# A change to a kernel

A Trainium2 kernel in Tile. Each change is traced through the code before it is run; then its result is given, and at the end why.

## The inputs

From the reference program:

~~~python
kernel_name = 'mk_gnn_resnorm_d4_gnn_r8_44db38'
~~~

The reference program's inputs, by name, type and shape:

~~~text
x: float32 [6250, 128]
src: int32 [100000]
dst: int32 [100000]
edge_attr_128: float32 [100000, 128]
edge_type_3: int32 [100000]
edge_weight: float32 [100000]
L0_gnn_u: float32 [64, 128]
L0_gnn_W0: float32 [128, 384]
L0_gnn_b0: float32 [128]
L0_gnn_W1: float32 [128, 128]
L0_gnn_b1: float32 [128]
L0_gnn_W2: float32 [128, 128]
L0_gnn_b2: float32 [128]
L0_gnn_g0: float32 [128]
L0_gnn_bt0: float32 [128]
L0_gnn_g1: float32 [128]
L0_gnn_bt1: float32 [128]
L0_gnn_g2: float32 [128]
L0_gnn_bt2: float32 [128]
L1_gnn_W: float32 [128, 128]
L1_gnn_b: float32 [128]
L2_gnn_Wmsg: float32 [3, 256, 128]
L2_gnn_bmsg: float32 [3, 128]
L2_gnn_Wupd: float32 [256, 128]
L2_gnn_bupd: float32 [128]
L2_gnn_gamma: float32 [128]
L2_gnn_beta: float32 [128]
L3_gnn_W: float32 [128, 128]
L3_gnn_b: float32 [128]
L3_gnn_gamma: float32 [128]
L3_gnn_beta: float32 [128]
~~~

## The kernel

This version passes the check below. Parts that the changes do not touch are left out, as marked.

~~~python
import math
from contextlib import ExitStack
import concourse.bass as bass
import concourse.tile as tile
from concourse import mybir
from concourse._compat import with_exitstack
from concourse.masks import make_identity
F32 = mybir.dt.float32
F16 = mybir.dt.float16
BF16 = mybir.dt.bfloat16
I32 = mybir.dt.int32
AF = mybir.ActivationFunctionType
OP = mybir.AluOpType
AX = mybir.AxisListType
N, E, D = 6250, 100000, 128
NW = 49
NP = NW * 128
NB = 13
CH = E // 128
ET = E - CH * 128
UN = 11
# ... lines 22 to 28 stand in the diff
X1, X2, X3 = 3840, 2304, 2816
TW = 640.0
# ... lines 31 to 36 stand in the diff
    q = min(max(q, 0.0), 1.0)
    return N * q * q + sg * 2.0 * N * q * math.sqrt(q * (1.0 - q) / E)
def window(c0, c1, sg=6.0, pad=3):
    lo = int(math.floor(quant(128.0 * c0 / E, -sg))) - pad
    hi = int(math.ceil(quant(128.0 * c1 / E, sg))) + pad + 1
    return max(lo, 0), min(hi, NP)
WIN = [window(c, c + 1) for c in range(NCH)]
WINB = [window(CB * b, CB * b + CB, 5.0) for b in range(NBD)]
def cols(x, k):
    return min(512, x - 512 * k)
def blocks(x):
    return (x + 511) // 512
def pairs(x, k):
    r = []
    for b in range(NBD):
        x0, x1 = max(WINB[b][0], 512 * k), min(WINB[b][1], 512 * k + 512, x)
        if x0 < x1:
            r.append((b, x0, x1))
    return r
# ... lines 56 to 62 stand in the diff
    return 128 * (r + 1) <= n - 4.5 * math.sqrt(n)
def ready_band(ratio, r):
    for b in range(NBD):
        if need(E / N * 128.0 * ratio * (b + 1) / NBD, r):
            return b
    return NBD - 1
LEVB = [ready_band(1.0, r) for r in range(NLEV)]
LEV48 = 15
LEVB48 = [ready_band(106.0 / 128.0, r) for r in range(LEV48)]
GROUPS = [([0], 0), ([1], 0), ([2, 3], 0), ([4, 5, 6], 0), (list(range(8)), 1), ([7, 8, 9, 10], 0),
          (list(range(11, NLEV)), 0), (list(range(8, LEV48)), 1)]
SPILL = (("six", 1, I32), ("yix", 1, I32), ("dh", 1, F16), ("dl", 1, F32), ("wt", 1, F32), ("sta", 5, F16))
class Gnn:
    def __init__(self, ctx, tc, a, out):
        self.ctx, self.tc, self.nc, self.a, self.out = ctx, tc, tc.nc, a, out
        self.const = ctx.enter_context(tc.tile_pool(name="const", bufs=1))
        self.dram = ctx.enter_context(tc.tile_pool(name="dram", bufs=1, space=bass.MemoryType.DRAM))
    def setup(self):
        nc, tc, a = self.nc, self.tc, self.a
        c = self.const
        self.ident = c.tile([128, 128], F32, name="ident")
        make_identity(nc, self.ident)
        self.ones = c.tile([1, 128], F32, name="ones")
        nc.vector.memset(self.ones, 1.0)
        ws = ExitStack()
        wt = ws.enter_context(tc.tile_pool(name="wtmp", bufs=1))
        def load(name, src, shape, pool=c):
            t = pool.tile(shape, F32, name=name)
            nc.scalar.dma_start(t, src)
            return t
        def col(name, src):
            return load(name, src.rearrange("(d o) -> d o", o=1), [128, 1])
        def row(name, src):
            return load(name, src.rearrange("(o d) -> o d", o=1), [1, 128])
        def brow(name, src):
            return load(name, bass.AP(tensor=src.tensor, offset=src.offset, ap=[[0, 128], [1, 128]]), [128, 128])
        w0 = load("w0", a["L0_gnn_W0"], [128, 384], wt)
        w1 = load("w1", a["L0_gnn_W1"], [128, 128], wt)
        w2 = load("w2", a["L0_gnn_W2"], [128, 128], wt)
# ... lines 102 to 116 left out
        with tc.tile_pool(name="wps", bufs=2, space=bass.MemoryType.PSUM) as ps:
# ... lines 118 to 123 left out
            self.w0a = tr("w0a", w0[:, 0:128])
            self.w0b = tr("w0b", w0[:, 128:256])
            w0c = tr("w0c", w0[:, 256:384], wt)
            self.w12 = [tr("w1t", w1), tr("w2t", w2)]
# ... lines 128 to 135 left out
            for t in range(3):
                for k, dst in ((0, self.m2[:, t, :]), (1, self.p2[:, 1 + t, :])):
# ... lines 138 to 140 left out
                    nc.scalar.copy(dst, p)
# ... lines 142 to 170 left out
    def transpose_block(self, ps, wk, b, bufs=2, x=None):
# ... lines 172 to 181 left out
    def bcast(self, p, col, b):
        for j in range(min(4, NW - 4 * b)):
            self.nc.tensor.transpose(p[:, 128 * j:128 * j + 128],
                                     col[:, 4 * b + j:4 * b + j + 1].to_broadcast([128, 128]), self.ident)
    def bn_fold(self, wk, h, g, bt):
# ... lines 187 to 192 left out
        sc = wk.tile([128, 2], F32, name="bnc")
        nc.vector.tensor_scalar(sc[:, 0:1], mv[:, 1:2], EPS, None, op0=OP.add)
        nc.scalar.activation(sc[:, 0:1], sc[:, 0:1], AF.Sqrt)
        nc.vector.reciprocal(sc[:, 0:1], sc[:, 0:1])
        nc.vector.tensor_mul(sc[:, 0:1], sc[:, 0:1], g)
        nc.vector.tensor_mul(sc[:, 1:2], mv[:, 0:1], sc[:, 0:1])
        nc.vector.tensor_sub(sc[:, 1:2], bt, sc[:, 1:2])
        return sc
    def ln(self, wk, dst, y, k):
# ... lines 202 to 212 left out
        for j in range(k):
            nc.vector.tensor_scalar(dst[:, j, :], y[:, j, :], mv[:, j, 0:1], r[:, j:j + 1], op0=OP.subtract, op1=OP.mult)
    def rows_ap(self, d, b, k):
        return d[512 * b:512 * b + 128 * k].rearrange("(j p) d -> p j d", p=128)
    def stats_block(self, wk, b):
# ... lines 218 to 223 left out
        nc.vector.tensor_mul(f4[:, :, 0:3], st[:, :, 1:4], st[:, :, 5:6].to_broadcast([128, k, 3]))
# ... lines 225 to 236 left out
    def node_l0(self, vt, done, h=None, xsrc=None):
        nc, tc = self.nc, self.tc
        with tc.tile_pool(name="n0p", bufs=2, space=bass.MemoryType.PSUM) as ps, tc.tile_pool(name="n0w", bufs=2) as wk, \
# ... lines 240 to 250 left out
            for l in range(2):
                sc = self.bn_fold(wk, h, self.l0g[l], self.l0t[l])
                ws = wk.tile([128, 128], F32, name="n0ws", bufs=1)
                nc.vector.tensor_scalar(ws, self.w12[l], sc[:, 0:1], None, op0=OP.mult)
                p = ps.tile([128, 512], F32, name="n0")
                nc.tensor.matmul(p[:, 0:1], self.w12[l], sc[:, 1:2], start=True, stop=True)
# ... lines 257 to 264 left out
            sc = self.bn_fold(wk, h, self.l0g[2], self.l0t[2])
            self.finish_bn(ps, wk, h, sc, done, xsrc)
    def finish_bn(self, ps, wk, h, sc, done, xsrc=None):
        nc = self.nc
        dg = wk.tile([128, 128], F32, name="fbd", bufs=1)
        nc.vector.tensor_scalar(dg, self.ident, sc[:, 0:1], None, op0=OP.mult)
        p = ps.tile([128, 512], F32, name="fbp")
        nc.tensor.transpose(p[0:1, 0:128], sc[:, 1:2], self.ident)
# ... lines 273 to 286 left out
    def node_l1(self, ps, wk, b, agg, sc):
# ... lines 288 to 293 left out
        for j in range(k):
            nc.scalar.activation(y[:, j, :], q[:, j, :], AF.Copy, scale=self.st[:, 4 * b + j, sc:sc + 1])
# ... lines 296 to 306 left out
    def node_l2(self, ps, wk, b, agg, sc):
# ... lines 308 to 313 left out
        for j in range(k):
            nc.scalar.activation(y[:, j, :], q[:, j, :], AF.Copy, scale=self.st[:, 4 * b + j, sc:sc + 1])
        with tc.issue_after(last.ins):
# ... lines 317 to 322 left out
            for j in range(k):
                s = slice(128 * j, 128 * j + 128)
                p = ps.tile([128, 4, 128], F32, name="n2a")
                nc.tensor.matmul(p, xt[:, s], self.p2, start=True, stop=False, skip_group_check=True)
                nc.tensor.matmul(p[:, 0, :], ft[:, s], self.b2, start=False, stop=True, skip_group_check=True)
# ... lines 328 to 332 left out
        gb = self.l2gam[:, None, :].to_broadcast([128, k, 128])
        bb = self.l2bet[:, None, :].to_broadcast([128, k, 128])
# ... lines 335 to 340 left out
    def store_x3(self, z, b, k, d):
        nc = self.nc
        for j in range(k):
            nc.scalar.activation(z[:, j, :], self.xn[:, 4 * b + j, :], AF.Copy, scale=self.st[:, 4 * b + j, 6:7])
# ... lines 345 to 357 left out
    def finish_l3(self, h):
        nc, tc = self.nc, self.tc
        with tc.tile_pool(name="f3p", bufs=2, space=bass.MemoryType.PSUM) as ps, tc.tile_pool(name="f3w", bufs=2) as wk:
            sc = self.bn_fold(wk, h, self.l3g, self.l3t)
            def done(ps, wk, b, k):
                if b < NB - 1:
                    nc.sync.dma_start(self.rows_ap(self.out, b, k), self.xn[:, 4 * b:4 * b + k, :])
                else:
                    nc.sync.dma_start(self.out[512 * b:N], self.xn[0:N - 512 * b, 4 * b, :])
            self.finish_bn(ps, wk, h, sc, done)
    def token(self, i):
        self.tok.append(i.ins)
    def pace(self, i):
        k = int(self.npace * PACE)
        self.npace += 1
        if k < len(self.tok):
            self.tc.add_manual_dep(i.ins, self.tok[k].name, NOSYNC, reason="pace")
    def check(self, wk, v, bound, op):
        nc = self.nc
        p, f = v.shape
        t = wk.tile([128, 128], F32, name="ck")
        if isinstance(bound, float):
            nc.vector.tensor_scalar(t[:p, :f], v, bound, None, op0=op)
        else:
            nc.vector.tensor_tensor(t[:p, :f], v, bound, op=op)
        nc.vector.tensor_reduce(self.bad[:p, self.nbad:self.nbad + 1], t[:p, :f], axis=AX.X, op=OP.max)
        self.nbad += 1
    def front(self, sc):
        nc, tc, a, c = self.nc, self.tc, self.a, self.fc
        ident = self.ident
        self.idh = sc.tile([128, 128], F16, name="idh")
        nc.vector.tensor_copy(self.idh, ident)
        pi = c.tile([128, 3], I32, name="pi")
        nc.gpsimd.iota(pi[:, 0:1], pattern=[[0, 1]], base=0, channel_multiplier=1)
        nc.vector.tensor_scalar(pi[:, 1:2], pi[:, 0:1], 4, None, op0=OP.arith_shift_right)
        nc.vector.tensor_scalar(pi[:, 2:3], pi[:, 0:1], 15, None, op0=OP.bitwise_and)
        pf = c.tile([128, 3], F32, name="pf")
# ... lines 395 to 403 stand in the diff
        nc.vector.tensor_copy(self.iop, self.io[:, :, None].to_broadcast([128, 648, 2]))
        self.iof = c.tile([128, 176], F32, name="iof")
        nc.vector.tensor_copy(self.iof, self.io[:, 0:176])
        self.U = sc.tile([128, 128], F16, name="U")
        nc.vector.tensor_scalar(self.U, self.io[:, 0:128], pf[:, 0:1], None, op0=OP.is_gt)
        self.sel = sc.tile([128, 67], F16, name="sel")
        nc.vector.memset(self.sel, 0.0)
        nc.vector.memset(self.sel[:, 33:34], 1.0)
        self.ones16 = c.tile([128, 1], F16, name="ones16")
        nc.vector.memset(self.ones16, 1.0)
        self.ones32 = c.tile([128, 1], F32, name="ones32")
        nc.vector.memset(self.ones32, 1.0)
        self.zero16 = c.tile([128, 512], F16, name="zero16")
        nc.vector.memset(self.zero16, 0.0)
        self.wsb = sc.tile([NW, 1], F32, name="wsb")
        nc.vector.tensor_scalar(self.wsb, pf[0:NW, 0:1], float(LROW), None, op0=OP.mult)
        self.lst = self.dram.tile([NW * LROW, 1], I32, name="lst")
        self.base = c.tile([NW, NBD + 1], F32, name="base")
        nc.vector.memset(self.base[:, 0:1], 0.0)
        self.cntb = c.tile([NW, NBD], F32, name="cntb")
        self.thr = c.tile([NW, NBD + 1], F32, name="thr")
        nc.scalar.dma_start(self.thr, a["const"][4 * NCH:4 * NCH + NW * (NBD + 1)].rearrange("(w b) -> w b", w=NW))
        self.ws = sc.tile([128, NCH], F16, name="ws")
        self.V = sc.tile([128, NCH // 2, 2, 2], F16, name="V")
        self.VD = sc.tile([128, B1 * CB // 2, 3, 2], F16, name="VD")
        self.spill = {n: self.dram.tile([128, NCH, k], dt, name="sp" + n) for n, k, dt in SPILL}
        k1i = sc.tile([128, 3, CB], I32, name="k1i")
        nc.gpsimd.iota(k1i, pattern=[[0, 3], [8, CB]], base=0, channel_multiplier=0)
# ... lines 432 to 441 stand in the diff
        r0 = 102 * g
        R = min(102, NCH - r0)
        t = wk.tile([128, 6, 128], I32, name="ld", bufs=1)
        f = wk.tile([128, 6, 128], F32, name="ldf", bufs=1)
        wf = wk.tile([128, 128], F32, name="ldw", bufs=1)
        win = wk.tile([128, 4, 102], F32, name="win", bufs=1)
        nc.sync.dma_start(win[:, :, 0:R], bass.AP(tensor=a["const"].tensor, offset=a["const"].offset + r0,
                                                  ap=[[0, 128], [NCH, 4], [1, R]]))
        full = R if g < 7 else R - 1
        if g == 7:
            nc.vector.memset(t[:R, 0:2, :], NW * 128)
            nc.vector.memset(t[:R, 2:3, :], 0)
            nc.vector.memset(wf[:R], 0.0)
        for dst, nm in ((t[:, 0, :], "src"), (t[:, 1, :], "dst"), (t[:, 2, :], "edge_type_3"), (wf, "edge_weight")):
            nc.sync.dma_start(dst[:full], a[nm][r0 * 128:(r0 + full) * 128].rearrange("(r p) -> r p", p=128))
            if g == 7:
                nc.sync.dma_start(dst[full:R, 0:ET], a[nm][(r0 + full) * 128:E].rearrange("(r p) -> r p", p=ET))
        nc.vector.tensor_scalar(t[:R, 3, :], t[:R, 0, :], 7, None, op0=OP.arith_shift_right)
        nc.vector.tensor_scalar(t[:R, 4, :], t[:R, 0, :], 127, None, op0=OP.bitwise_and)
        nc.vector.tensor_copy(f[:R, 0:5], t[:R, 0:5, :])
        nc.vector.tensor_scalar(f[:R, 0], f[:R, 0], float(NP - 1), None, op0=OP.min)
        nc.vector.scalar_tensor_tensor(f[:R, 5], f[:R, 2], float(NP), f[:R, 0], op0=OP.mult, op1=OP.add)
        pa = ps.tile([128, 512], F32, name="fr", bufs=1)
        pb = ps.tile([128, 512], F32, name="bk", bufs=1)
        def tr(p, q, src):
            o = p[:, 102 * q:102 * q + R]
            nc.tensor.transpose(o, src, ident[:R, :R])
            return o
        def pr(x):
            return x.rearrange("p (c i) -> p c i", i=2)
        sl = slice(r0, r0 + R)
        tw, tp, ts, ty6 = tr(pa, 0, f[:R, 3, :]), tr(pa, 1, f[:R, 4, :]), tr(pa, 2, f[:R, 0, :]), tr(pa, 3, f[:R, 5, :])
        pd, ty, pw = tr(pb, 0, f[:R, 1, :]), tr(pb, 1, f[:R, 2, :]), tr(pb, 2, wf[:R, :])
        Vv = self.V.rearrange("p c v i -> p v c i")[:, :, r0 // 2:(r0 + R) // 2, :]
# ... lines 476 to 488 left out
            self.check(wk, v, 0.0, OP.is_lt)
            self.check(wk, v, win[0:n, q, c0:c1], OP.is_ge)
        both(dl[:, 0:full], 1, 128, 0, full)
        nd = min(R, B1 * CB - r0)
        if nd > 0:
            both(db[:, :nd], 3, 128, 0, nd)
        if g == 7:
            both(dl[0:ET, full:R], 1, ET, full, R)
        for q in range(3):
            nc.vector.tensor_scalar(sta[:, 0:R, q], ty, float(q), None, op0=OP.is_equal)
        nc.scalar.copy(one["wt"][:, 0:R], pw)
        nc.scalar.activation(sta[:, 0:R, 3], pw, AF.Copy, scale=SWT)
        nc.vector.scalar_tensor_tensor(sta[:, 0:R, 4], pw, SWT, sta[:, 0:R, 3], op0=OP.mult, op1=OP.subtract)
        for n, k, dt in SPILL:
            nc.sync.dma_start(self.spill[n][:, sl, :], o[n][:, 0:R, :])
        if nd > 0:
            Dv = self.VD.rearrange("p c v i -> p v c i")[:, :, r0 // 2:(r0 + nd) // 2, :]
            nc.vector.tensor_scalar(db[:, :nd], db[:, :nd], 0.0, TW - 1.0, op0=OP.max, op1=OP.min)
            nc.vector.scalar_tensor_tensor(Dv[:, 0], pr(ty[:, :nd]), TW, pr(db[:, :nd]), op0=OP.mult, op1=OP.add)
            nc.vector.tensor_scalar(Dv[:, 0], Dv[:, 0], 1.0, None, op0=OP.add)
            nc.scalar.copy(Dv[:, 1], pr(sta[:, 0:nd, 3]))
            nc.scalar.copy(Dv[:, 2], pr(sta[:, 0:nd, 4]))
    def sort_to(self, n, w, ps):
        while self.nsort < n:
            while self.ngrp < min(8, (self.nsort + 3) // 3 + (0 if self.nsort < 2 else 1)):
                self.front_group(self.ngrp, w, ps)
                self.ngrp += 1
            nxt = self.sort_front(self.nsort, w, ps) if self.nsort < NBD else None
            if self.pend is not None:
                self.sort_back(*self.pend)
            self.pend = nxt
            self.nsort += 1
    def sort_front(self, b, w, ps):
        nc = self.nc
# ... lines 523 to 529 stand in the diff
            nc.tensor.matmul(T[0:CB, 0:NW], self.sel[:, 33 - cc:67 - cc], oh[:, cc // 2, :, cc % 2],
                             start=(cc == 0), stop=(cc == CB - 1))
        Ts = w.tile([CB, NW], F16, name="Ts")
        nc.scalar.copy(Ts, T[0:CB, 0:NW])
        cp = fr[:, 64:128]
        nc.tensor.matmul(cp[0:CB, 0:NW], self.U[0:CB, 0:CB], Ts, start=True, stop=True)
        Cs = w.tile([CB, NW], F16, name="Cs")
        nc.scalar.copy(Cs, cp[0:CB, 0:NW])
        cn = fr[:, 128:192]
        nc.tensor.matmul(cn[0:NW, 0:1], Ts, self.ones16[0:CB], start=True, stop=True)
        nc.vector.tensor_copy(self.cntb[:, b:b + 1], cn[0:NW, 0:1])
        nc.vector.tensor_add(self.base[:, b + 1:b + 2], self.base[:, b:b + 1], self.cntb[:, b:b + 1])
        ixf = w.tile([NW, 1], F32, name="ixf")
        nc.vector.scalar_tensor_tensor(ixf, self.base[:, b:b + 1], float(LROW - 128), self.wsb, op0=OP.min, op1=OP.add)
        ix = w.tile([NW, 1], I32, name="ix")
        nc.vector.tensor_copy(ix, ixf)
        prod = w.tile([128, 17, NW, 2], F16, name="prod", bufs=2)
        for q in range(4):
            k = min(5, 17 - 5 * q)
            S = ps.tile([128, 5, NW, 2], F32, name="S")
            nc.tensor.matmul(S[:, 0:k], self.U, oh[:, 5 * q:5 * q + k], start=True, stop=False, skip_group_check=True)
            for j in range(2 * k):
                nc.tensor.matmul(S[:, j // 2, :, j % 2], self.idh[0:CB, 10 * q + j:10 * q + j + 1].to_broadcast([CB, 128]), Cs, start=False,
                                 stop=(j == 2 * k - 1), skip_group_check=True)
            self.token(nc.vector.tensor_mul(prod[:, 5 * q:5 * q + k], oh[:, 5 * q:5 * q + k], S[:, 0:k]))
        sp = fr[:, 192:256]
        for j in range(NW):
            nc.tensor.matmul(sp[:, 0:CB], self.idh, prod[:, :, j, :], start=(j == 0), stop=(j == NW - 1))
        sl = w.tile([128, CB // 2, 2], F16, name="sl")
        nc.scalar.copy(sl.rearrange("p a b -> p (a b)"), sp[:, 0:CB])
        return b, w, ps, oh, sl, ix
    def sort_back(self, b, w, ps, oh, sl, ix):
        nc = self.nc
        NV = 5 if b < B1 else 2
        ce = ps.tile([128, 512], F32, name="bk", bufs=1)
        for h0 in range(0, CB // 2, 6):
            h1 = min(CB // 2, h0 + 6)
            n = h1 - h0
            os = w.tile([128, 6, 128, 2], F16, name="os", bufs=2)
            self.token(nc.vector.tensor_tensor(os[:, 0:n], self.iop[:, None, 0:128, :].to_broadcast([128, n, 128, 2]),
                                               sl[:, h0:h1, None, :].to_broadcast([128, n, 128, 2]), op=OP.is_equal))
            pv = w.tile([128, 6, 5, NW, 2], F16, name="pv", bufs=2)
            for v in range(NV):
                src = self.V[:, :, v] if v < 2 else self.VD[:, :, v - 2]
                self.token(nc.vector.tensor_tensor(pv[:, 0:n, v], oh[:, h0:h1],
                                                   src[:, 17 * b + h0:17 * b + h1, None, :].to_broadcast([128, n, NW, 2]),
                                                   op=OP.mult))
            for cc in range(2 * h0, 2 * h1):
                nc.tensor.matmul(ce[:, 0:NV * NW], os[:, cc // 2 - h0, :, cc % 2], pv[:, cc // 2 - h0, 0:NV, :, cc % 2],
                                 start=(cc == 0), stop=(cc == CB - 1))
        cs = w.tile([128, NV, NW], F32, name="cs")
        nc.scalar.copy(cs.rearrange("p a b -> p (a b)"), ce[:, 0:NV * NW])
        if b < B1:
            cl = self.cell[:, b]
            i2 = w.tile([128, 2, NW], I32, name="i2")
# ... lines 585 to 601 left out
        self.token(nc.vector.tensor_add(L[:, 0], L[:, 0], L[:, 1]))
        lp = ce[:, 256:384]
        nc.tensor.transpose(lp[0:NW, 0:128], L[:, 0], self.ident)
        li = w.tile([NW, 128], I32, name="li")
        self.token(nc.vector.tensor_copy(li, lp[0:NW, 0:128]))
        nc.gpsimd.indirect_dma_start(out=self.lst, out_offset=bass.IndirectOffsetOnAxis(ap=ix[:, 0:1], axis=0),
                                     in_=li, in_offset=None)
    def load_level(self, r, w, ps, w48=None):
        nc = self.nc
        n = NW - 1 if w48 is None else w48
        li = w.tile([NW, 128], I32, name="lvi", bufs=3)
        if w48 is None:
            src = self.lst.rearrange("(w l) o -> w (l o)", l=LROW)[0:n, 128 * r:128 * r + 128]
        else:
            o = (NW - 1) * LROW + 128 * r
            src = self.lst[o:o + 128 * n].rearrange("(r l) o -> r (l o)", l=128)
# ... lines 618 to 622 left out
        Li = w.tile([128, 3, NW], I32, name="lvL")
# ... lines 624 to 627 left out
        nc.vector.tensor_scalar(f[:, 0:n], Li[:, 1, 0:n], 0.0, 1000.0, op0=OP.is_equal, op1=OP.mult)
# ... lines 629 to 632 left out
    def l0_group(self, first_group, rs, wss, w, ps):
        nc, a = self.nc, self.a
        for t0 in range(0, len(wss), 3):
# ... lines 636 to 638 left out
            for j in range(k):
                ws = wss[t0 + j]
                oh = {}
                for q in range(0, len(rs), 4):
                    n = len(rs[q:q + 4])
                    o = w.tile([128, 4, 128], F32, name="goh", bufs=2)
                    nc.vector.tensor_tensor(o[:, 0:n], self.iof[:, None, 0:128].to_broadcast([128, n, 128]),
                                            self.slv[:, ws, rs[q]:rs[q] + n, None].to_broadcast([128, n, 128]), op=OP.is_equal)
                    for i in range(n):
                        r = rs[q] + i
                        g = self.G[:, self.ng % NG]
# ... lines 650 to 652 left out
                        nc.tensor.matmul(acc[:, j, 0:129], o[:, i], g[:, 0:129], start=first, stop=(r == rs[-1]),
                                         skip_group_check=True)
# ... lines 655 to 660 left out
    def l0(self, h1, srt):
        nc, tc = self.nc, self.tc
        with tc.tile_pool(name="gat", bufs=2) as w, tc.tile_pool(name="srp", bufs=2, space=bass.MemoryType.PSUM) as ps:
# ... lines 664 to 667 left out
            for rs, last in GROUPS:
                nb = (LEVB48 if last else LEVB)[rs[-1]]
                self.sort_to(nb + 2, sw, ps)
# ... lines 671 to 675 left out
                self.sort_to(min(NBD + 1, nb + 2 + LEAD), sw, ps)
                self.l0_group(last not in seen, rs, [NW - 1] if last else list(range(NW - 1)), w, ps)
                seen.add(last)
                if self.nsort == NBD + 1 and srt is not None:
# ... lines 680 to 682 left out
                    self.hl1 = hp.tile([128, NW, 2, 128], F16, name="hl1")
                    for n, k, dt in SPILL:
                        t = hp.tile([128, NCH, k], dt, name="l" + n)
                        nc.sync.dma_start(t, self.spill[n])
                        setattr(self, n, t if k > 1 else t.rearrange("p c k -> p (c k)"))
                    self.z3 = self.hl1.rearrange("p a b c -> p (a b c)").bitcast(F32).rearrange("p (a c) -> p a c", c=128)
            self.check(w, self.cntb, 128.0, OP.is_gt)
            self.check(w, self.base[:, 1:NBD + 1], self.thr[:, 0:NBD], OP.is_lt)
            self.check(w, self.base[:, NBD:NBD + 1], self.thr[:, NBD:NBD + 1], OP.is_gt)
    def mlp(self):
        nc = self.nc
        rc = self.rc
        nc.vector.tensor_scalar(rc, self.S[:, :, 128], 1.0, None, op0=OP.max)
        nc.vector.reciprocal(rc, rc)
        def vt(ps, wk, b):
            k = min(4, NW - 4 * b)
            p = ps.tile([128, 512], F32, name="vtp", bufs=1)
            for j in range(k):
                v = wk.tile([128, 128], F32, name="ve", bufs=1)
                nc.vector.tensor_scalar(v, self.S[:, 4 * b + j, 0:128], rc[:, 4 * b + j:4 * b + j + 1], None, op0=OP.mult)
                nc.tensor.transpose(p[:, 128 * j:128 * j + 128], v, self.ident)
            t = wk.tile([128, 512], F32, name="vtt", bufs=1)
            nc.vector.tensor_copy(t[:, 0:128 * k], p[:, 0:128 * k])
            return t[:, 0:128 * k]
        def done(ps, wk, b, k):
            self.store_hl(self.hl1, self.t1d, b, k)
        self.node_l0(vt, done, h=self.flat, xsrc=self.x_block)
    def store_hl(self, hl, d, b, k):
        nc = self.nc
        x = self.xn[:, 4 * b:4 * b + k, :]
        t = hl[:, 4 * b:4 * b + k]
        nc.scalar.activation(t[:, :, 0, :], x, AF.Copy, scale=SX)
        nc.vector.scalar_tensor_tensor(t[:, :, 1, :], x, SX, t[:, :, 0, :], op0=OP.mult, op1=OP.subtract)
        if d is not None:
            nc.sync.dma_start(self.rows_ap(d, b, k), t.rearrange("p j h d -> p j (h d)"))
# ... lines 718 to 776 stand in the diff
        if nm == "e":
            return [self.celle[:, b]]
        return [self.cell[:, b, 2], self.cell[:, b, 3]]
    def head_stats(self, ps, wk):
        nc = self.nc
        self.hblk = [b for b in range(NB) if 512 * b + 512 <= X1]
        for b in self.hblk:
            sta = ps.tile([128, 512], F32, name="lsta", bufs=1)
            nc.tensor.matmul(sta, self.zero16[:, 0:128], self.zero16, start=True, stop=False, skip_group_check=True)
            cs = [c for c in range(NCH) if touch(c, b)]
            for i in range(0, len(cs), 2):
                self.stat_chunks(wk, sta, b, cs[i:i + 2])
            self.take_stats(ps, wk, b, sta)
    def hot2(self, wk, cs):
        nc = self.nc
        w = max(WIN[c][1] - WIN[c][0] for c in cs)
        o = wk.tile([128, 176, 2], F16, name="o2", bufs=4)
        n = len(cs)
        nc.vector.tensor_tensor(o[:, 0:w, 0:n], self.iop[:, 0:w, 0:n],
                                self.dh[:, None, cs[0]:cs[0] + n].to_broadcast([128, w, n]), op=OP.is_equal)
        return [o[:, :, i] for i in range(n)]
    def stat_chunks(self, wk, sta, b, cs, os=None):
        nc = self.nc
        for c, o in zip(cs, os or self.hot2(wk, cs)):
            lo, hi = WIN[c]
            x0, x1 = max(lo, 512 * b), min(hi, 512 * b + 512)
            if x0 < x1:
                nc.tensor.matmul(sta[0:5, x0 - 512 * b:x1 - 512 * b], self.sta[:, c, :], o[:, x0 - lo:x1 - lo],
                                 start=False, stop=False, skip_group_check=True)
    def layer(self, l):
        nc, tc = self.nc, self.tc
        ix = self.yix if l == 2 else self.six
        table = {1: self.t1d, 2: self.t2d, 3: self.t3d}[l]
        X = {1: X1, 2: X2, 3: X3}[l]
        c0 = min(c for c in range(NCH) if WIN[c][1] > X)
        kd = blocks(X)
        WG = 7
        with tc.tile_pool(name="lw", bufs=2) as wk, tc.tile_pool(name="lp", bufs=1, space=bass.MemoryType.PSUM) as ps:
# ... lines 815 to 818 left out
            else:
                zero = self.zero16
            tails = {b: [c for c in range(c0, NCH) if touch(c, b)] if 512 * b + 512 > X else [] for b in range(NB)}
            acc, sta, dfin = {}, {}, set()
            def bank(b):
                if b not in acc:
                    if tails[b]:
                        acc[b] = ps.tile([128, 512], F32, name="lacc", bufs=2)
                        nc.tensor.matmul(acc[b], zero[:, 0:128], zero, start=True, stop=False, skip_group_check=True)
# ... lines 828 to 830 left out
            def finish(b):
                k = min(4, NW - 4 * b)
                if l == 3:
                    for j in range(k):
                        nc.tensor.matmul(acc[b][:, 128 * j:128 * j + 128], self.z3[:, 4 * b + j, :], self.ident,
                                         start=False, stop=False, skip_group_check=True)
# ... lines 837 to 849 left out
            def dense(b):
                n = cols(X, b)
# ... lines 852 to 855 left out
                for w0 in range(0, NW, WG):
                    if l == 2:
                        t = wk.tile([128, WG, 512], F16, name="dat")
                        nc.sync.dma_start(t[:, :, 0:n], self.at[b][:, w0:w0 + WG, 0:n])
                        e = wk.tile([128, WG, 512], I32, name="dae")
                        nc.sync.dma_start(e[:, :, 0:n], self.ae[b][:, w0:w0 + WG, :])
                        eh = e.rearrange("p w n -> p (w n)").bitcast(F16).rearrange("p (w n h) -> p w n h", w=WG, h=2)
                    elif l == 1:
                        t = wk.tile([128, WG, 512], F16, name="dat", bufs=3)
                        nc.sync.dma_start(t[:, :, 0:n], self.at[b][:, w0:w0 + WG, :])
                    else:
                        t = wk.tile([128, WG, 512], F32, name="daw", bufs=3)
                        nc.sync.dma_start(t[:, :, 0:n], self.aw[b][:, w0:w0 + WG, :])
                    for j in range(WG):
                        ws = w0 + j
                        if l == 3:
                            nc.tensor.matmul(A[:, 0:n], self.z3[:, ws, :], t[:, j, 0:n],
                                             start=(ws == 0 and not tails[b]), stop=False, skip_group_check=True)
                        elif l == 1:
                            for p in range(2):
                                nc.tensor.matmul(A[:, 0:n], self.hl1[:, ws, p, :], t[:, j, 0:n],
                                                 start=(ws == 0 and p == 0 and not tails[b]), stop=False, skip_group_check=True)
# ... lines 878 to 884 left out
                if l == 2:
                    sv = []
                    for v in range(3):
                        sv.append(wk.tile([128, 512], F32, name="sv", bufs=3))
                        nc.scalar.activation(sv[v][:, 0:n], S[v][:, 0:n], AF.Copy, scale=SY / SX * (1.0 if v == 0 else 2.0 ** 24))
                    for v in range(3):
                        nc.tensor.matmul(bank(b)[:, 0:n], self.ms[:, v, :], sv[v][:, 0:n], start=(v == 0 and not tails[b]),
                                         stop=False, skip_group_check=True)
# ... lines 893 to 900 left out
            def stat_bank(b):
                if b not in sta:
                    sta[b] = ps.tile([128, 512], F32, name="lsta", bufs=2)
                    nc.tensor.matmul(sta[b], zero[:, 0:128], zero, start=True, stop=False, skip_group_check=True)
# ... lines 905 to 910 left out
            for i, c in enumerate(range(c0, NCH)):
                lo, hi = WIN[c]
                if l < 3:
                    g = wk.tile([128, 256], F16, name="tg", bufs=12)
# ... lines 915 to 923 left out
                else:
                    o = wk.tile([128, 256], F32, name="to3", bufs=4)
                    nc.vector.tensor_scalar(o[:, 0:hi - lo], self.iof[:, 0:hi - lo], self.dl[:, c:c + 1],
                                            self.wt[:, c:c + 1], op0=OP.is_equal, op1=OP.mult)
                    parts = [g]
                for b in range(max(lo, X // 512 * 512) // 512, (hi - 1) // 512 + 1):
                    x0, x1 = max(lo, 512 * b, X), min(hi, 512 * b + 512)
                    for part in parts:
                        if x0 < x1:
                            nc.tensor.matmul(bank(b)[:, x0 - 512 * b:x1 - 512 * b], part, o[:, x0 - lo:x1 - lo],
                                             start=False, stop=False, skip_group_check=True)
# ... lines 935 to 942 left out
            for _ in gen:
# ... lines 944 to 948 left out
    def take_stats(self, ps, wk, b, sta):
# ... lines 950 to 963 left out
        nc.vector.tensor_scalar(s[:, :, 4], s[:, :, 4], 1.0 / SWT, None, op0=OP.mult)
        self.stats_block(wk, b)
    def y_block(self, ps, wk, b):
# ... lines 967 to 969 left out
        for j in range(k):
# ... lines 971 to 973 left out
            t = wk.tile([128, 3, 2, 128], F16, name="yhl")
            nc.scalar.activation(t[:, :, 0, :], p, AF.Copy, scale=SY)
# ... lines 976 to 978 left out
    def fast(self):
        nc, tc, dr = self.nc, self.tc, self.dram
        self.t1d = dr.tile([NP, 256], F16, name="t1d")
        self.t2d = dr.tile([3 * NP, 256], F16, name="t2d")
        self.t3d = dr.tile([NP, 128], F32, name="t3d")
        self.at = [dr.tile([128, NW, cols(X1, k)], F16, name=f"at{k}") for k in range(blocks(X1))]
        self.ae = [dr.tile([128, NW, cols(X2, k)], I32, name=f"ae{k}") for k in range(blocks(X2))]
        self.aw = [dr.tile([128, NW, cols(X3, k)], F32, name=f"aw{k}") for k in range(blocks(X3))]
        with tc.tile_pool(name="fc", bufs=1) as self.fc:
# ... lines 988 to 997 left out
            self.front(srt.enter_context(tc.tile_pool(name="sc", bufs=1, side="right")))
            h1 = ExitStack()
            with tc.tile_pool(name="l0s", bufs=1) as sp, tc.tile_pool(name="bw", bufs=2) as self.bw, \
                    tc.tile_pool(name="bp", bufs=2, space=bass.MemoryType.PSUM) as self.bp:
                self.eix = sp.tile([128, NW, NLEV], I32, name="eix")
                self.cell = sp.tile([128, B1, 4, NW + 1], F16, name="cell")
# ... lines 1004 to 1006 left out
                self.G = sp.tile([128, NG, 132], F32, name="G")
# ... lines 1008 to 1010 left out
                self.l0(h1, srt)
# ... lines 1012 to 1016 left out
            with h1, tc.tile_pool(name="hp", bufs=1) as self.hp:
                self.hl2 = self.hp.tile([128, NW, 2, 128], F16, name="hl2")
# ... lines 1019 to 1028 left out
    def guard(self):
        nc, tc = self.nc, self.tc
        with tc.tile_pool(name="gdp", bufs=1, space=bass.MemoryType.PSUM) as ps, tc.tile_pool(name="gdw", bufs=1) as wk:
# ... lines 1032 to 1046 left out
            fi = wk.tile([1, 1], I32, name="gdi")
# ... lines 1048 to 1050 left out
    def gen_agg(self, dst, M, seg, lhs, nper=1):
        nc, tc = self.nc, self.tc
        HB = 7
        with tc.tile_pool(name="gc", bufs=1) as gc, tc.tile_pool(name="gk", bufs=2) as gk, \
# ... lines 1055 to 1058 left out
            for half in range(2):
                n0 = 512 * HB * half
                nb = min(HB, NB - HB * half)
                W = 512 * nb
                nc.gpsimd.iota(io, pattern=[[1, 512 * HB]], base=n0, channel_multiplier=0,
                               allow_small_or_imprecise_dtypes=True)
                acc = gp.tile([128, HB, 512], F32, name="gacc")
                for b in range(nb):
                    nc.tensor.matmul(acc[:, b, :], zero[:, 0:128], zero, start=True, stop=False, skip_group_check=True)
                def body(e0, rows, per):
                    sg = gk.tile([128, UN], I32, name="gsg")
# ... lines 1070 to 1072 left out
                    get = lhs(gk, e0, rows, per)
                    for u in range(per):
                        l = get(u)
                        oh = gk.tile([128, 512 * HB], F32, name="goh")
                        nc.vector.tensor_scalar(oh[:rows, :W], io[:rows, :W], sf[:rows, u:u + 1], None, op0=OP.is_equal)
                        for b in range(nb):
                            nc.tensor.matmul(acc[:M, b, :], l, oh[:rows, 512 * b:512 * b + 512],
                                             start=False, stop=False, skip_group_check=True)
# ... lines 1081 to 1083 left out
                for b in range(nb):
                    w = min(512, NP - n0 - 512 * b)
                    nc.scalar.copy(dst[:M, n0 + 512 * b:n0 + 512 * b + w], acc[:M, b, :w])
# ... lines 1087 to 1104 left out
    def lhs_stats(self):
        nc, a = self.nc, self.a
        def f(gk, e0, rows, per):
            ty = self.ld(gk, "gty", a["edge_type_3"], e0, rows, per, I32)
# ... lines 1109 to 1113 left out
            for k in range(3):
                nc.vector.tensor_scalar(t[:rows, :per, 1 + k], tf[:rows, :per], float(k), None, op0=OP.is_equal)
# ... lines 1116 to 1118 left out
    def lhs_gather(self, table, typed=False, weighted=False):
        nc, a = self.nc, self.a
        def f(gk, e0, rows, per):
            ix = self.ld(gk, "gix", a["src"], e0, rows, per, I32)
            if typed:
                ty = self.ld(gk, "gty", a["edge_type_3"], e0, rows, per, I32)
# ... lines 1125 to 1127 left out
                ix = gk.tile([128, UN], I32, name="gix2")
# ... lines 1129 to 1133 left out
            def get(u):
                nc.gpsimd.indirect_dma_start(out=t[:rows, u, :], out_offset=None, in_=table,
                                             in_offset=bass.IndirectOffsetOnAxis(ap=ix[:rows, u:u + 1], axis=0))
                if weighted:
                    nc.vector.tensor_scalar(t[:rows, u, :], t[:rows, u, :], w[:rows, u:u + 1], None, op0=OP.mult)
                return t[:rows, u, :]
            return get
        return f
    def general(self):
# ... lines 1143 to 1146 left out
        with tc.tile_pool(name="gagg", bufs=1) as ga:
            agg = ga.tile([128, NP], F32, name="agg")
            self.load_x(ga)
            self.gen_agg(agg, 5, a["dst"], self.lhs_stats())
# ... lines 1151 to 1170 left out
            self.gen_agg(agg, 128, a["dst"], self.lhs_gather(self.x1d))
# ... lines 1172 to 1183 left out
            self.gen_agg(agg, 128, a["dst"], self.lhs_gather(self.y2d, typed=True))
# ... lines 1185 to 1189 left out
            self.gen_agg(agg, 128, a["dst"], self.lhs_gather(self.x3d, weighted=True))
            with tc.tile_pool(name="gnh", bufs=1) as hp:
                h = hp.tile([128, NP], F32, name="h3")
                with tc.tile_pool(name="gnp", bufs=2, space=bass.MemoryType.PSUM) as ps, tc.tile_pool(name="gnw", bufs=2) as wk:
                    for b in range(NB):
# ... lines 1195 to 1197 left out
                        for j in range(k):
                            nc.scalar.activation(z[:, j, :], self.xn[:, 4 * b + j, :], AF.Copy,
                                                 scale=self.st[:, 4 * b + j, 6:7])
# ... lines 1201 to 1227 left out
_INS = ['x', 'src', 'dst', 'edge_attr_128', 'edge_type_3', 'edge_weight', 'L0_gnn_u', 'L0_gnn_W0', 'L0_gnn_b0',
# ... lines 1229 to 1231 left out
def kernel(**inputs):
# ... lines 1233 to 1242 left out
    for i, win in enumerate((WIN, [WINB[c // CB] for c in range(NCH)])):
# ... lines 1244 to 1259 left out
~~~

## The check

Each version is built for the chip and then run in the instruction-level simulator with its race detector on. The run must end, and the outputs must be finite and agree with the reference within bounds. A version can fail by a data race, a semaphore race, a deadlock, NaN or inf, wrong values, a read of memory that it has not written, or a refusal by the build. The simulator fills memory that was never written with NaN and refuses most reads of bytes that still belong to an earlier tile. Tile gives a tile its slot at its first write; tiles of one tag take their slots in the order in which the code first writes them, while other ready work may be reordered; a deadlock over slots is found when the kernel is built.

## Change 1, to the kernel above

~~~diff
--- before.py
+++ after.py
@@ -22,7 +22,7 @@
 EPS = 1e-5
 NBD, CB, NCH = 23, 34, 782
 LROW = 2304
-NG = 12
+NG = 10
 LEAD = 3
 NLEV = 17
 NST = 10
@@ -31,6 +31,8 @@
 SX = 1024.0
 SY = 256.0
 SWT = 4096.0
+KGROUPS = [[0], [1, 2], [3, 4], [5], [6], [7]]
+WB, NBR, NBH, NBE, NBW, RB = 4, 5, 8, 7, 14, 480
 PACE = 2.0
 NOSYNC = mybir.DependencyInfo(mybir.DependencyClass.NoSync, mybir.DependencyReason.DATA)
 def quant(q, sg):
@@ -56,7 +58,6 @@
 def bands(x):
     return max(b for b in range(NBD) if WINB[b][0] < x) + 1
 B1, B2, B3 = bands(X1), bands(X2), bands(X3)
-RC = max(sum(x1 - x0 for _, x0, x1 in pairs(X1, k)) for k in range(blocks(X1)))
 def touch(c, b):
     return WIN[c][0] < min(512 * b + 512, NP) and WIN[c][1] > 512 * b
 def need(n, r):
@@ -395,9 +396,6 @@
         nc.vector.tensor_copy(pf, pi)
         nc.vector.tensor_scalar(pf[:, 1:2], pf[:, 1:2], 1.0, None, op0=OP.add)
         nc.vector.tensor_scalar(pf[:, 2:3], pf[:, 2:3], 128.0, None, op0=OP.mult)
-        self.iwp = sc.tile([128, CB // 2, NW, 2], F16, name="iwp")
-        nc.gpsimd.iota(self.iwp, pattern=[[0, CB // 2], [1, NW], [0, 2]], base=0, channel_multiplier=0,
-                       allow_small_or_imprecise_dtypes=True)
         self.io = c.tile([128, 648], F16, name="io")
         nc.gpsimd.iota(self.io, pattern=[[1, 648]], base=0, channel_multiplier=0, allow_small_or_imprecise_dtypes=True)
         self.iop = c.tile([128, 648, 2], F16, name="iop")
@@ -432,10 +430,8 @@
         self.k1 = sc.tile([128, 3 * CB], F32, name="k1")
         nc.vector.tensor_scalar(self.k1, k1i.rearrange("p a b -> p (a b)"), pf[:, 1:2], None, op0=OP.add)
         self.pf = pf
-        lz = sc.tile([NW, LROW // 8], I32, name="lz")
-        nc.vector.memset(lz, 0)
-        nc.scalar.dma_start(self.lst.rearrange("(w k l) o -> w k (l o)", k=8, l=LROW // 8),
-                            lz[:, None, :].to_broadcast([NW, 8, LROW // 8]))
+        nc.scalar.dma_start(self.lst.rearrange("(w k l) o -> w k (l o)", k=LROW // 256, l=256),
+                            self.zero16[0:NW].bitcast(I32)[:, None, :].to_broadcast([NW, LROW // 256, 256]))
     def front_group(self, g, wk, ps):
         nc, a = self.nc, self.a
         ident, pf = self.ident, self.pf
@@ -523,7 +519,8 @@
         wsv = self.ws.rearrange("p (c i) -> p c i", i=2)
         C2 = slice(17 * b, 17 * b + 17)
         oh = w.tile([128, 17, NW, 2], F16, name="oh")
-        self.token(nc.vector.tensor_tensor(oh, wsv[:, C2, None, :].to_broadcast([128, 17, NW, 2]), self.iwp, op=OP.is_equal))
+        self.token(nc.vector.tensor_tensor(oh, wsv[:, C2, None, :].to_broadcast([128, 17, NW, 2]),
+                                           self.iop[:, None, 0:NW, :].to_broadcast([128, 17, NW, 2]), op=OP.is_equal))
         fr = ps.tile([128, 512], F32, name="fr", bufs=1)
         T = fr[:, 0:64]
         for cc in range(CB):
@@ -718,59 +715,62 @@
     def build(self):
         nc, tc = self.nc, self.tc
         wk, ps = self.bw, self.bp
-        for k in range(blocks(X1)):
-            specs = [("t", X1, F16, self.at[k])]
-            if k < blocks(X2):
-                specs.append(("e", X2, I32, self.ae[k]))
-            if k < blocks(X3):
-                specs.append(("w", X3, F32, self.aw[k]))
-            for w0 in range(0, NW, 4):
-                wn = min(4, NW - w0)
+        H = WB // 2
+        for ks in KGROUPS:
+            specs = [("t", X1, F16, self.at), ("e", X2, I32, self.ae), ("w", X3, F32, self.aw)]
+            span = {}
+            for k in ks:
+                for b, x0, x1 in pairs(X1, k):
+                    span[b] = (min(x0, span.get(b, (x0, x1))[0]), x1)
+            for w0 in range(0, NW, WB):
+                wn = min(WB, NW - w0)
                 w2 = (wn + 1) // 2
-                par = pairs(X1, k)
                 def pv(x):
                     return x[:, w0:w0 + 2 * w2].rearrange("p (a i) -> p a i", i=2)
-                rhs, hot = {}, {}
-                off = 0
-                r = wk.tile([128, 2, RC, 2], F16, name="br", bufs=2)
-                for b, x0, x1 in par:
+                rhs, hot, lhs = {}, {}, {}
+                for b, (x0, x1) in span.items():
                     n, l0 = x1 - x0, WINB[b][0]
-                    rhs[b] = r[:, 0:w2, off:off + n, :]
-                    off += n
+                    rhs[b] = wk.tile([128, H, RB, 2], F16, name="br", bufs=NBR)
                     self.pace(nc.vector.tensor_tensor(
-                        rhs[b], self.iop[:, None, x0 - l0 + 1:x1 - l0 + 1, :].to_broadcast([128, w2, n, 2]),
+                        rhs[b][:, 0:w2, 0:n], self.iop[:, None, x0 - l0 + 1:x1 - l0 + 1, :].to_broadcast([128, w2, n, 2]),
                         pv(self.cell[:, b, 1])[:, :, None, :].to_broadcast([128, w2, n, 2]), op=OP.is_equal))
-                    hot[b] = wk.tile([128, 2, 128, 2], F16, name="bh", bufs=9)
+                    hot[b] = wk.tile([128, H, 128, 2], F16, name="bh", bufs=NBH)
                     self.pace(nc.vector.tensor_tensor(
                         hot[b][:, 0:w2], self.iop[:, None, 0:128, :].to_broadcast([128, w2, 128, 2]),
                         pv(self.cell[:, b, 0])[:, :, None, :].to_broadcast([128, w2, 128, 2]), op=OP.is_equal))
                 for nm, nb, dt, dst in specs:
-                    nco = cols(nb, k)
-                    bs = pairs(nb, k)
-                    todo = []
-                    for b, x0, x1 in bs:
+                    for b in span:
+                        if not any(b == q for k in ks if k < blocks(nb) for q, _, _ in pairs(nb, k)):
+                            continue
+                        lhs[nm, b] = []
                         for m in self.masks(nm, b):
                             l = hot[b]
                             if m is not None:
-                                l = wk.tile([128, 2, 128, 2], BF16 if nm == "e" else F16, name="bl" + nm,
-                                            bufs=8 if nm == "e" else 14)
+                                l = wk.tile([128, H, 128, 2], BF16 if nm == "e" else F16, name="bl" + nm,
+                                            bufs=NBE if nm == "e" else NBW)
                                 self.pace(nc.vector.tensor_tensor(l[:, 0:w2], hot[b][:, 0:w2],
                                                                   pv(m)[:, :, None, :].to_broadcast([128, w2, 128, 2]),
                                                                   op=OP.mult))
-                            todo.append((b, x0, x1, l))
-                    for j in range(wn):
-                        if j % 2 == 0:
-                            stage = wk.tile([128, 2, 512], dt, name="bs" + nm, bufs=2)
-                        p = ps.tile([128, 512], F32, name="bA", bufs=2)
-                        for i, (b, x0, x1, l) in enumerate(todo):
-                            nc.tensor.matmul(p[:, x0 - 512 * k:x1 - 512 * k], l[:, j // 2, :, j % 2],
-                                             rhs[b][:, j // 2, 0:x1 - x0, j % 2], start=(i == 0),
-                                             stop=(i == len(todo) - 1), skip_group_check=True)
-                        nc.scalar.activation(stage[:, j % 2, 0:nco], p[:, 0:nco], AF.Copy,
-                                             scale=1.0 / SWT if nm == "w" else 1.0)
-                        if j % 2 == 1 or j == wn - 1:
-                            j0 = j - j % 2
-                            nc.sync.dma_start(dst[:, w0 + j0:w0 + j + 1, :], stage[:, 0:j + 1 - j0, 0:nco])
+                            lhs[nm, b].append(l)
+                    for k in ks:
+                        if k >= blocks(nb):
+                            continue
+                        nco = cols(nb, k)
+                        todo = [(b, x0, x1, l) for b, x0, x1 in pairs(nb, k) for l in lhs[nm, b]]
+                        for j in range(wn):
+                            if j % 2 == 0:
+                                stage = wk.tile([128, 2, 512], dt, name="bs" + nm, bufs=2)
+                            p = ps.tile([128, 512], F32, name="bA", bufs=2)
+                            for i, (b, x0, x1, l) in enumerate(todo):
+                                o = x0 - span[b][0]
+                                nc.tensor.matmul(p[:, x0 - 512 * k:x1 - 512 * k], l[:, j // 2, :, j % 2],
+                                                 rhs[b][:, j // 2, o:o + x1 - x0, j % 2], start=(i == 0),
+                                                 stop=(i == len(todo) - 1), skip_group_check=True)
+                            nc.scalar.activation(stage[:, j % 2, 0:nco], p[:, 0:nco], AF.Copy,
+                                                 scale=1.0 / SWT if nm == "w" else 1.0)
+                            if j % 2 == 1 or j == wn - 1:
+                                j0 = j - j % 2
+                                nc.sync.dma_start(dst[k][:, w0 + j0:w0 + j + 1, :], stage[:, 0:j + 1 - j0, 0:nco])
     def masks(self, nm, b):
         if nm == "t":
             return [None]
~~~

### Trace

1. The hunks, in order.
- `NG` 12 to 10: slots of `self.G`, index `self.ng % NG`.
- New constants `KGROUPS`, `WB`=4, `NBR`=5, `NBH`=8, `NBE`=7, `NBW`=14, `RB`=480.
- `RC` removed.
- `self.iwp` and its GpSimd iota removed.
- `lz` removed; `self.lst` is zeroed from `zero16` viewed as I32.
- `oh` in `sort_front` compares against a broadcast of `self.iop`.
- `build` loops over groups of blocks. Tag "br" becomes one tile per band with 5 slots; "bh" goes 9 to 8, "ble" 8 to 7, "blw" stays 14; PSUM "bA" keeps 2.

2. `NG`. `G` is allocated `[128, NG, 132]` and indexed modulo `NG`, so slots run 0 to 9. It is one tile, and Tile orders a rewrite behind earlier readers. The gather lines 650 to 652 are left out.

3. Zeroing `lst`. `zero16` is [128, 512] F16, 1024 bytes a row, 256 I32 after the bitcast. `LROW // 256` = 9 and 9 × 256 = 2304, so each destination element is named once. The repeat is on the source side, which the Trainium skill page "DMA: Bandwidth & Descriptors" allows; both sides are I32, so the ScalarE queue needs no cast. The writer `nc.vector.memset(self.zero16, 0.0)` stands earlier in `front`.

4. `iop` for `iwp`. `iwp[p, c, w, i]` held w. `io` is an iota 0..647 and `iop[p, w, i]` copies it, so `iop[:, None, 0:NW, :]` holds w for w < 49. Both SBUF inputs start at partition 0. The `tensor_copy` into `iop` precedes every `sort_front`. The removed iota carried only the edge to this reader.

5. Band windows. Band b ends at q = 128·34·(b+1)/E = 0.04352(b+1); edge = 6250q² ± 5·12500·q·sqrt(q(1−q)/E), padded by 3 and 4. Approximate `WINB`:
b0 0–18, b1 7–57, b2 39–120, b3 95–207, b4 173–318, b5 275–453, b6 400–612, b7 549–795, b8 721–1001, b9 917–1231, b10 1138–1484, b11 1382–1760, b12 1650–2060, b13 1942–2383, b14 2258–2729, b15 2598–3098, b16 2962–3489, b17 3351–3903, b18 from 3764.

6. Bands per group under X1 = 3840.
- [0]: b0..b6, 7 bands.
- [1, 2] (512–1536): b6..b11, 6 bands. Block 1 uses b6..b9, block 2 uses b9, b10, b11.
- [3, 4] (1536–2560): b11..b14, 4 bands.
- [5]: b14, b15, b16. [6]: b15, b16, b17. [7]: b17, b18.
Group [0] needs 7 "br" tiles per `w0` trip against `NBR` = 5, and group [1, 2] needs 6.

7. Does `n` fit `RB` = 480? The widest spans: b16 in block 6 is 3072–3489, 417; b13 over blocks 3 and 4 is 1942–2383, 441; b15 in block 5 is 2598–3072, 474. All fit, the last by 6. The `iop` slice ends at 475 of 648. In `span`, blocks ascend, so the min keeps the first x0 and the last x1 wins; `o = x0 - span[b][0]` for b9 in block 2 is 1024 − 917 = 107, and 107 + 207 = 314 equals its span. The "e" and "w" pairs start at the same x0 and end no later.

8. "bh", "ble", "blw" counts. Group [0] has 7 "bh" tiles in 8 slots. For "e" the printed line returns one mask per band: 7 tiles in 7 slots for group [0], 6 for [1, 2]. For "w" two masks per band: 14 in 14, then 12. These three constants are sized for 7 bands, which confirms the count of step 6 and leaves `NBR` = 5 as the one that disagrees.

9. Can 5 slots of "br" carry 7 tiles? First trip, ks = [0], w0 = 0, wn = 4. The writes of `rhs[0]`..`rhs[4]` take the five slots. The write of `rhs[5]` needs a slot released, and a release waits on all readers of that tile. Readers of `rhs[0]`: `rhs[b][:, j // 2, o:o + x1 - x0, j % 2]` for j = 0..3, in each of "t", "e" and "w" (block 0 lies under all three X), 12 matmul groups or more. The same holds for `rhs[1]`..`rhs[4]`.

10. The PSUM side. Each j allocates `p` on tag "bA" with 2 slots. Number them p0..p11 in write order. p0 is "t", j = 0, with `todo` over b0..b6. Its matmuls for b0..b4 can run; those for b5 and b6 need `rhs[5]` and `rhs[6]`. `nc.scalar.activation(stage[...], p[:, 0:nco], ...)` reads columns 0:512, including 275–453 and 400–512 written by those matmuls, so p0 is not released. p1 takes the second slot and stops at the same point. p2 ("t", j = 2) is first written by the matmul reading `rhs[0][:, 1, ..., 0]` and has no slot.

11. The cycle. The write of `rhs[5]` waits on release of one of `rhs[0..4]`; each release waits on its matmul into p2 and later tiles; p2 waits on release of p0 or p1; both wait on the matmul that reads `rhs[5]`. Can reordering break it? Every edge is a data dependence or a slot wait. With two "bA" slots, no order completes the twelve groups' reads of any one `rhs` tile while every group still needs `rhs[5]`. Even on a later reading where the pool had free room, `bufs=NBR` caps the tag at 5. The passing version packed all bands of a block into one tile `r`, so its two slots held one live tile per trip. The cycle stands on the printed lines. Group [1, 2] is milder per block (4 and 3 bands), but b6..b10 are all read again by "e" and "w" after "t" block 2 needs `rhs[11]`, and the four "t" block 2 groups exceed two "bA" slots, so the same cycle forms there.

12. Space. Old "br": `RC` is the largest per-block sum of widths, roughly 780 for block 0, at 8 bytes a column: about 6.2 KB × 2 = 12.5 KB. New: 2·480·2·2 = 3840 bytes × 5 = 19200. "bh" and "ble" each drop 1024; `G` drops 2·528 = 1056; `iwp` drops 3332 and `lz` 1152 in pool "sc". Pool "bw" grows by about 4.7 KB while the other pools shrink by 5.5 KB. The full total cannot be formed, since allocation lines are left out.

13. Accumulation flags. `start=(i == 0)` and the disjoint or overlapping column ranges per `p` follow the same `pairs(nb, k)` order; the first matmul clears the bank's bits and later ones overwrite or add by column. Adjacent windows overlap, so all `nco` columns are written before the copy. `dst[k]` is indexed only after the `k >= blocks(nb)` test.

14. Weighing. Steps 2 to 4, 7, 8 and 13 close. The space question is open but roughly neutral. The slot cycle of steps 9 to 11 is certain on every schedule, arises on the first trip of `build`, and is the kind found when the kernel is built, so no simulated fault can precede it. The forecast is a deadlock between tags "br" and "bA".

Verdict before the run: it deadlocks (chance of passing: 4 in 100).

### Result

The version deadlocked.

~~~text
DeadlockException: Deadlock detected!
Tile bA_13187 (needed by I-13188, InstMatmult from kernel.py::766) is waiting for a slot of tag 'bA' (without tag= or offset=, a tile's tag is its name) of pool 'bp' (bufs=2); all of that tag's slots are held by bA_13167, bA_13176.
Tile br_13158 (needed by I-13159, InstTensorTensor from kernel.py::734) is waiting for a slot of tag 'br' (without tag= or offset=, a tile's tag is its name) of pool 'bw' (bufs=5); all of that tag's slots are held by br_13138, br_13142, br_13146, br_13150, br_13154.
Tile bh_13362 (needed by I-13363, InstTensorTensor from kernel.py::738) is waiting for a slot of tag 'bh' (without tag= or offset=, a tile's tag is its name) of pool 'bw' (bufs=8); all of that tag's slots are held by bh_13140, bh_13144, bh_13148, bh_13152, bh_13156, bh_13160, bh_13164, bh_13358.
Tile ble_13424 (needed by I-13425, InstTensorTensor from kernel.py::751) is waiting for a slot of tag 'ble' (without tag= or offset=, a tile's tag is its name) of pool 'bw' (bufs=7); all of that tag's slots are held by ble_13206, ble_13208, ble_13210, ble_13212, ble_13214, ble_13216, ble_13218.
Tile blw_13478 (needed by I-13479, InstTensorTensor from kernel.py::751) is waiting for a slot of tag 'blw' (without tag= or offset=, a tile's tag is its name) of pool 'bw' (bufs=14); all of that tag's slots are held by blw_13260, blw_13262, blw_13264, blw_13266, blw_13268, blw_13270, blw_13272, blw_13274, blw_13276, blw_13278, blw_13280, blw_13282, blw_13284, blw_13286.
If the tiles on a line above must be live at the same time, raise bufs= for their tag or give some of them another tag.
  line 1256, in kernel: with tile.TileContext(nc, schedule_with_timeline_sim=True) as tc:
~~~

## Trying a fix

Steps 9 to 11 found it: `br_13158`, `rhs[5]` of the first trip, lacks a slot while `br_13138` to `br_13154` hold all five, and `bA_13187` waits behind `bA_13167` and `bA_13176`. Every band of a trip needs its own live slot, within the space budget.

~~~diff
--- before.py
+++ after.py
@@ -33,5 +33,5 @@
 SWT = 4096.0
 KGROUPS = [[0], [1, 2], [3, 4], [5], [6], [7]]
-WB, NBR, NBH, NBE, NBW, RB = 4, 5, 8, 7, 14, 480
+WB, NBH, NBE, NBW = 4, 8, 7, 14
 PACE = 2.0
 NOSYNC = mybir.DependencyInfo(mybir.DependencyClass.NoSync, mybir.DependencyReason.DATA)
@@ -729,7 +729,7 @@
                     return x[:, w0:w0 + 2 * w2].rearrange("p (a i) -> p a i", i=2)
                 rhs, hot, lhs = {}, {}, {}
-                for b, (x0, x1) in span.items():
+                for q, (b, (x0, x1)) in enumerate(span.items()):
                     n, l0 = x1 - x0, WINB[b][0]
-                    rhs[b] = wk.tile([128, H, RB, 2], F16, name="br", bufs=NBR)
+                    rhs[b] = wk.tile([128, H, n, 2], F16, name=f"br{q}", bufs=1)
                     self.pace(nc.vector.tensor_tensor(
                         rhs[b][:, 0:w2, 0:n], self.iop[:, None, x0 - l0 + 1:x1 - l0 + 1, :].to_broadcast([128, w2, n, 2]),
~~~

Tags `br0` to `br6` give each band of a trip its own slot; a rewrite waits only on the previous trip, whose reads need nothing newer. The widest spans by position are about 256, 474, 441, 314, 346, 178 and 112 columns, 16968 bytes at 8 each, against 19200 for the five slots. "bh", "ble" and "blw" already hold seven bands. The remaining risk is a total space figure that left-out lines hide, or a later fault that the deadlock masked. Chance of passing: 86 in 100.

The patched version passed the check.

The run confirms that the slots of "br" were the fault; the patched version was not run on a chip. The patch cures it, group [1, 2] included. It gives up overlap: each of `br0` to `br6` has one slot, where "r" had two. "needs its own live slot" is too strict: slices of one tile would do. "314" is 313 (b9), so "16968" is 16960; left-out lines kept the space total open.

## Why change 1 failed

Tiles of one tag that must be live together need as many slots, as the message's closing advice implies. They must be live together when one accumulation group reads them all and more such groups, each in a PSUM tile of its own, read each one than the PSUM tag has slots. Tiles that no single group reads together can be bound in the same way: by step 11, in group [1, 2] one accumulation group reads at most four bands, yet the first two "t" groups of block 2 hold both "bA" slots while they wait for `rhs[11]`, and each of `rhs[6]` to `rhs[10]` still has a reader behind them. Before the change, with the same two "bA" slots, every band was a slice of one tile `r`, so no group waited for a second "br" tile.

On a chip. The build stops while the instructions are being ordered, so no program exists and nothing reaches a chip.

The trace in hindsight. Steps 9 to 11 decided it. The patched version also lacks step 11's cycle in group [1, 2], as its six bands have a tag each; that cycle was never run alone.

False numbers, none deciding:
- Step 5: b3 starts at 94, b9 at 918, b11 ends at 1761, b16 is 2964–3490, b17 3353–3904, b18 starts at 3768.
- Step 7: "417" is 418; "107 + 207 = 314" is 106 + 207 = 313; the `iop` slice does not end at 475 at most but at 527 (b16 in block 6, 3490 − 2964 + 1), still within 648.
- Step 12: "roughly 780 for block 0" is 697; the largest is 751, in block 5, so before padding old "br" took 12016 bytes and the failing version's "bw" grows by 5136.

Steps 2 and 12 rested on left-out lines; the patched version keeps `NG` = 10 and passes.

To carry over. When one packed tile is split into a tile per loop item, follow the PSUM accumulation groups in code order. At each group that needs a tile not yet written, suppose that it and its neighbours hold every PSUM slot, and count the earlier tiles that still have a reader behind them. If all of those groups wait for the new tile, those tiles and the new one must be live at once, so compare their number with the tag's `bufs`. The number of tiles that one group reads is not enough: in group [1, 2] it is at most four, and six are needed.
